# A change to a kernel

A Trainium2 kernel in raw Bass for eight cores. Each change is traced through the code before it is run; then its result is given, and at the end why.

## The inputs

From the reference program:

~~~python
kernel_name = 'mk_cond_resid_d2_seqx_r8_51d876'
~~~

The reference program's inputs, by name, type and shape, before any split over the cores:

~~~text
x: float32 [8, 128, 256]
cond_2048: float32 [8, 256]
L0_cond_Wq: float32 [128, 128]
L0_cond_Wo: float32 [128, 128]
L1_cond_ada_w: float32 [256, 1536]
L1_cond_ada_b: float32 [1536]
L1_cond_qkv_w: float32 [256, 6144]
L1_cond_qkv_b: float32 [6144]
L1_cond_out_w: float32 [2048, 256]
L1_cond_out_b: float32 [256]
L1_cond_ffn_w1: float32 [256, 1024]
L1_cond_ffn_b1: float32 [1024]
L1_cond_ffn_w2: float32 [1024, 256]
L1_cond_ffn_b2: float32 [256]
~~~

## The kernel

This version passes the check below. Parts that the changes do not touch are left out, as marked.

~~~python
from contextlib import ExitStack
import concourse.bass as bass
from concourse import mybir
F32 = mybir.dt.float32
F32R = mybir.dt.float32r
ALU = mybir.AluOpType
ACT = mybir.ActivationFunctionType
AX = mybir.AxisListType
P = 128
CORES = 8
T = 256
D = 128
NH0, DK = 8, 16
NH1, DH = 16, 128
DIM, INNER, MLP = T, NH1 * DH, 4 * T
KT = DIM // P
NEG = 1e30
LN_EPS = 1e-6
HEAD_ROWS = 32
MASK_ROW = DK
MAX_ROW = DK + 1
TILES = 2
TILE_HEADS = NH0 // TILES
HALF_SCALE1 = float(DH) ** -0.25
ROW = 32
ROWS = P // ROW
PAIRS = NH1 // 2
HPG = 4
GROUPS = NH1 // HPG
MB = MLP // P
AT = 4
V_STEPS = (0, 3, 5)
SPLIT_MB = MB - 2
FIRST_BUSY, LN_BUSY = 6, (4, 3)
X_IN, W_REP, ROLES = 0, T, T + TILES * P
FRONT = ROLES + 3
MASK, TEMB, ADA_B, QKV_B, B1 = 0, T, T + 2, T + 14, T + 62
TABLE = T + 70
def row_roles():
    import numpy as np
    t = np.zeros((P, 3), np.float32)
    for j in range(TILE_HEADS):
        o = j * HEAD_ROWS
        t[o:o + DK, 0] = DK ** -0.5
        t[o + MASK_ROW] = NEG, -NEG, 1.0
        t[o + MAX_ROW, 1] = 1.0
    return t
def build_program(nc, front, table, rows, wo_t, ada_w, w_qk, w_v, w_out, w_1, w_2, out):
    ctx = ExitStack()
    with ctx:
        def sb(name, shape, dt=F32):
            return ctx.enter_context(nc.sbuf_tensor(name, shape, dt))
        semaphores = {}
        def s(name):
            if name not in semaphores:
                semaphores[name] = ctx.enter_context(nc.semaphore("s_" + name))
            return semaphores[name]
# ... lines 58 to 67 left out
        ident = sb("ident", [P, P])
        ada = sb("ada", [P, 3, KT, 2 * DIM])
        temb_wide = sb("temb_wide", [P, KT, ROW])
        mod_rows = sb("mod_rows", [P, 2, P])
        gate_rows = sb("gate_rows", [P, 2, P])
        mod = sb("mod", [P, 8])
# ... lines 74 to 77 left out
        moments = sb("moments", [P, 2, 2])
        deviation = sb("deviation", [P, 2])
        rstd = sb("rstd", [P, 2])
# ... lines 81 to 83 left out
        left = sb("left", [P, TILES, T])
        right = sb("right", [P, TILES, T])
        left_max = sb("left_max", [P, TILES, T])
        max_cols = sb("max_cols", [P, TILES, 2, P])
# ... lines 88 to 92 left out
        w1 = exp0[:, 0:4, :, :].rearrange("p h k t -> p (h k t)").rearrange("p (k n) -> p k n", k=KT)
        w2 = exp0[:, 4:8, :, :].rearrange("p h k t -> p (h k t)").rearrange("p (m n) -> p m n", m=MB)
        wqk = sb("wqk", [P, PAIRS, KT, 4, DH])
# ... lines 96 to 105 left out
        x2 = sb("x2", [P, DIM])
        warm = sb("warm", [P, 4])
        xn = sb("xn", [P, DIM])
        x1 = sb("x1", [P, KT, D])
        x2_t = sb("x2_t", [P, KT, D])
        result = sb("result", [P, DIM])
        prob = sb("prob", [P, 2, 2, D])
        prob_t = sb("prob_t", [P, 2, 2 * D])
        at = sb("at", [P, AT, 2, D])
        x_gate = sb("x_gate", [P, DIM])
        x_base = sb("x_base", [P, DIM])
        hidden = sb("hidden", [P, MB, D])
        hidden_h = sb("hidden_h", [P, MB, D], F32R)
        hidden_l = sb("hidden_l", [P, MB, D], F32R)
        banks = [ctx.enter_context(nc.psum_tensor(f"bank{i}", [P, 512], F32)) for i in range(8)]
        bank_z, bank_values, bank_warm = banks[4:6], banks[6], banks[7]
        bank_sums, bank_context, bank_out0 = (banks[0], banks[4]), (banks[1], banks[5]), banks[6]
        bank_rows, bank_mod, bank_gates = (banks[0], banks[3], banks[0]), (banks[1], banks[5]), [banks[i] for i in (3, 4, 5, 7)]
        bank_x1 = banks[4:6]
        bank_qk = banks[0:2]
        bank_v = banks[2]
        bank_s = banks[3:5]
        bank_t, bank_o = (banks[5], banks[0]), banks[7]
        bank_a = [banks[6]] * (PAIRS - 2) + [banks[1], banks[2]]
        bank_x2 = banks[3:5]
        bank_h = [banks[i] for i in (0, 1, 2, 5)]
        bank_f = banks[6]
        def three(pe, dst, ah, al, bh, bl, start, stop):
            pe.matmul(dst, al, bh, start=start, stop=False)
            pe.matmul(dst, ah, bl, start=False, stop=False)
            return pe.matmul(dst, ah, bh, start=False, stop=stop)
        def ln_moments(dve, l, src, ready, count):
            dve.wait_ge(ready, count)
            dve.bn_stats(stats[:, l, :], src).then_inc(s(f"ln_sums{l}"), 1)
            dve.wait_ge(s(f"ln_sums{l}"), 1)
            dve.bn_aggr(moments[:, l, :], stats[:, l, :]).then_inc(s(f"ln_moments{l}"), 1)
        def ln_deviation(act, l):
            if l == 0:
                act.wait_ge(s("epsilon"), 1)
            act.wait_ge(s(f"ln_moments{l}"), 1)
            act.activation(deviation[:, l:l + 1], moments[:, l, 1:2], ACT.Sqrt, bias=epsilon[:, :]).then_inc(s(f"ln_deviation{l}"), 1)
        def ln_normal(dve, l, src):
            dve.wait_ge(s(f"ln_deviation{l}"), 1)
            dve.reciprocal(rstd[:, l:l + 1], deviation[:, l:l + 1]).then_inc(s(f"ln_rstd{l}"), 1)
            dve.wait_ge(s(f"ln_rstd{l}"), 1)
            dve.tensor_scalar(xn[:, :], src, moments[:, l, 0:1], rstd[:, l:l + 1],
                              ALU.subtract, ALU.mult).then_inc(s(f"ln_normal{l}"), 1)
        def ln_turn(pe, l, bank):
            pe.wait_ge(s(f"ln_normal{l}"), 1)
            for k in range(KT):
                pe.transpose(bank[k][:, 0:P], xn[:, k * P:(k + 1) * P], ident[:, :]).then_inc(s(f"ln_turned{l}"), 1)
        def ln_modulate_act(act, l, bank, dst):
            act.wait_ge(s("modulation"), l + 1)
            act.wait_ge(s(f"ln_turned{l}"), 1)
            act.activation(dst[:, 0, :], bank[0][:, 0:P], ACT.Identity, bias=mod[:, 4 * l:4 * l + 1],
                           scale=mod[:, 4 * l + 2:4 * l + 3]).then_inc(s(f"ln_modulated{l}"), 1)
        def ln_modulate_dve(dve, l, bank, dst):
            dve.wait_ge(s("modulation"), l + 1)
            dve.wait_ge(s(f"ln_turned{l}"), 2)
            dve.tensor_scalar(dst[:, 1, :], bank[1][:, 0:P], mod[:, 4 * l + 3:4 * l + 4], mod[:, 4 * l + 1:4 * l + 2],
                              ALU.mult, ALU.add).then_inc(s(f"ln_modulated{l}"), 1)
        blk = ctx.enter_context(nc.Block())
        @blk.sync
        def _(sp):
            def load_ada(part):
                sp.dma_start(ada[:, part, :, :].rearrange("p k n -> p (k n)"), ada_w[part]).then_inc(s(f"ld_ada{part}"), 16)
            def load_qk(p):
                sp.dma_start(wqk[:, p, :, :, :].rearrange("p k w n -> p (k w n)"), w_qk[p])\
                  .then_inc(s(f"ld_qk{p}"), 16)
            def load_chunk(what, g):
                dst = (wv if what == "v" else wo)[:, g, :, :].rearrange("p a n -> p (a n)")
                sp.dma_start(dst, (w_v if what == "v" else w_out)[g]).then_inc(s(f"ld_{what}{g}"), 16)
            sp.dma_start(head[:, :], front).then_inc(s("ld_front"), 16)
            sp.dma_start(tab[:, :], table).then_inc(s("ld_table"), 16)
            sp.wait_ge(s("ld_front"), 16)
            load_ada(0)
            sp.dma_start(w_o[:, :, :, :], wo_t).then_inc(s("ld_w_o"), 16)
            load_qk(0)
            load_ada(1)
            load_qk(1)
            load_chunk("v", 0)
            sp.dma_start(row_b[:, :, :].rearrange("p a n -> p (a n)"), rows).then_inc(s("ld_rows"), 16)
            load_chunk("o", 0)
            load_qk(2)
            load_chunk("v", 1)
            load_qk(3)
            load_chunk("o", 1)
            load_qk(4)
            load_chunk("v", 2)
            load_ada(2)
            sp.wait_ge(s("weighed"), 2)
            sp.wait_ge(s("qk_biased"), 2)
            sp.dma_start(w2.rearrange("p m n -> p (m n)"), w_2).then_inc(s("ld_w2"), 16)
            sp.wait_ge(s("qk_biased"), 3)
            load_qk(5)
            load_chunk("o", 2)
            sp.wait_ge(s("qk_biased"), 4)
            load_qk(6)
            load_chunk("v", 3)
            sp.wait_ge(s("qk_biased"), 5)
            load_qk(7)
            load_chunk("o", 3)
            sp.wait_ge(s("qk_biased"), 6)
            sp.dma_start(w1.rearrange("p k n -> p (k n)"), w_1).then_inc(s("ld_w1"), 16)
            sp.wait_ge(s("result"), 1)
            sp.dma_start(out, result[:, :]).then_inc(s("stored"), 16)
            sp.wait_ge(s("stored"), 16)
        @blk.gpsimd
        def _(pool):
            pool.memset(ident[:, :], 0.0).then_inc(s("zeroed"), 1)
            pool.memset(ones_c[:, :, :], 0.0).then_inc(s("zeroed"), 1)
            pool.wait_ge(s("zeroed"), 2)
            pool.affine_select(out=ident[:, :], in_=ident[:, :], compare_op=ALU.not_equal, fill=1.0, base=0,
                               pattern=[[-1, P]], channel_multiplier=1).then_inc(s("constants"), 1)
            for a in range(2):
                pool.memset(ones_c[:, a, 16 * a:16 * a + 16], 1.0).then_inc(s("constants"), 1)
            pool.memset(max_cols[:, :, :, :], 0.0).then_inc(s("max_columns_zeroed"), 1)
            pool.memset(v_cols[:, :, :, :, :], 0.0).then_inc(s("value_columns_zeroed"), 1)
            pool.memset(epsilon[:, :], LN_EPS).then_inc(s("epsilon"), 1)
            pool.wait_ge(s("ld_table"), 16)
            for l in range(2):
                last = pool.tensor_scalar(mod_b[:, 4 * l:4 * l + 4], tab[:, ADA_B + 6 * l:ADA_B + 6 * l + 4], 1.0, 0.0,
                                          ALU.mult, ALU.add)
            last.then_inc(s("mod_b_copied"), 1)
            pool.wait_ge(s("mod_b_copied"), 1)
            scales = mod_b[:, :].rearrange("p (l i) -> p l i", l=2)[:, :, 2:4]
            pool.tensor_scalar(scales, scales, 1.0, None, ALU.add).then_inc(s("mod_b"), 1)
            pool.tensor_scalar(temb_wide[:, :, :], temb[:, :].unsqueeze(2).to_broadcast([P, KT, ROW]), 1.0, None, ALU.mult)\
                .then_inc(s("temb_wide"), 1)
            pool.tensor_scalar(qk_b[:, :].rearrange("p (h w) -> p w h", w=2),
                               qkv_b[:, 0:2 * NH1].rearrange("p (w h) -> p w h", w=2), HALF_SCALE1, None, ALU.mult)                .then_inc(s("qk_bias"), 1)
            pool.wait_ge(s("ln_modulated0"), KT)
            pool.wait_ge(s("rows_read"), 2)
            pool.tensor_tensor(gate_rows[:, 1, :], gate_rows[:, 0, :], row_b[:, 1, :], ALU.mult).then_inc(s("gate_bias_rows"), 1)
            pool.wait_ge(s("gates"), ROWS)
            for g in range(GROUPS):
                pool.wait_ge(s(f"ld_o{g}"), 16)
                pool.tensor_tensor(wo[:, g, :, :], wo[:, g, :, :],
                                   gate_bc[:, 0, :].unsqueeze(1).to_broadcast([P, HPG, DIM]), ALU.mult)\
                    .then_inc(s("weights_gated"), 1)
            for i in range(SPLIT_MB // 2):
                two = slice(2 * i, 2 * i + 2)
                pool.wait_ge(s("w2_gated"), i + 1)
                pool.tensor_scalar(w2_h[:, two, :], w2[:, two, :], 1.0, 0.0, ALU.mult, ALU.add).then_inc(s("w2_high"), 1)
                pool.wait_ge(s("w2_high"), i + 1)
                pool.tensor_tensor(w2_l[:, two, :], w2[:, two, :], w2_h[:, two, :].bitcast(F32), ALU.subtract)\
                    .then_inc(s("w2_split"), 1)
            pool.wait_ge(s("ln_modulated1"), KT)
            pool.tensor_tensor(x_base[:, :], x_base[:, :], x2[:, :], ALU.add).then_inc(s("x_base"), 1)
        @blk.tensor
        def _(pe):
            def keep_busy(n, bank):
                for _ in range(n):
                    pe.matmul(bank[:, 0:P], ones, ones, start=True, stop=True)
            def queries(g):
                if g == 0:
                    pe.wait_ge(s("ld_front"), 16)
                pe.matmul(bank_z[g][:, 0:T], w_rep[:, g, :], x_in[:, :], start=True, stop=True).then_inc(s("queries"), 1)
            def values():
                for k in range(2):
                    mm = pe.matmul(bank_values[:, k * P:(k + 1) * P], x_in[:, k * P:(k + 1) * P], w_q,
                                   start=True, stop=True)
                mm.then_inc(s("values"), 1)
            def scores_qk(g):
                pe.wait_ge(s("right"), g + 1)
                for k in range(2):
                    for j in range(TILE_HEADS):
                        o = HEAD_ROWS * j
                        if g == 1 and k == 0 and j == 2:
                            pe.wait_ge(s("value_columns"), 1)
                        mm = pe.matmul(banks[TILE_HEADS * g + j][:, k * T:(k + 1) * T],
                                       left[o:o + MAX_ROW, g, k * P:(k + 1) * P], right[o:o + MAX_ROW, g, :],
                                       start=True, stop=True)
                        if k == 1:
                            mm.then_inc(s("scores_q"), 1)
            def max_rows(g):
                pe.wait_ge(s("row_max"), TILE_HEADS * (g + 1))
                if g == 0:
                    pe.wait_ge(s("constants"), 3)
                for k in range(2):
                    mm = pe.transpose(banks[TILE_HEADS * g][:, k * P:(k + 1) * P], max_cols[:, g, k, :], ident[:, :])
                mm.then_inc(s("max_rows"), 1)
            def scores_kq(g):
                pe.wait_ge(s("left_with_max"), g + 1)
                for k in range(2):
                    for j in range(TILE_HEADS):
                        o = HEAD_ROWS * j
                        mm = pe.matmul(banks[TILE_HEADS * g + j][:, k * T:(k + 1) * T],
                                       right[o:o + MAX_ROW + 1, g, k * P:(k + 1) * P],
                                       left_max[o:o + MAX_ROW + 1, g, :], start=True, stop=True)
                        if k == 1:
                            mm.then_inc(s("scores_k"), 1)
            def rows_of(part, last=True):
                if part == 0:
                    pe.wait_ge(s("temb_wide"), 1)
                pe.wait_ge(s(f"ld_ada{part}"), 16)
                for k in range(KT):
                    for j in range(ROWS):
                        mm = pe.matmul(bank_rows[part][ROW * j:ROW * (j + 1), 0:P], temb_wide[:, k, :],
                                       ada[:, part, k, j * P:(j + 1) * P], start=(k == 0), stop=(last and k == KT - 1))
                if last:
                    mm.then_inc(s("rows"), 1)
            def gate_rows_of():
                rows_of(1, last=False)
                pe.wait_ge(s("ld_rows"), 16)
                for j in range(ROWS):
                    mm = pe.matmul(bank_rows[1][ROW * j:ROW * (j + 1), 0:P], ones[ROW * j:ROW * j + 1, 0:ROW],
                                   row_b[ROW * j:ROW * j + 1, 0, :], start=False, stop=True)
                mm.then_inc(s("rows"), 1)
            def turn_modulation(l):
                pe.wait_ge(s("rows_read"), 1 if l == 0 else 3)
                pe.transpose(bank_mod[l][:, 0:P], mod_rows[:, l, :], ident[:, :]).then_inc(s("modulation_turned"), 1)
            def spread():
                pe.wait_ge(s("rows_read"), 2)
                pe.wait_ge(s("gate_bias_rows"), 1)
                for a in range(2):
                    for j in range(ROWS):
                        mm = pe.matmul(bank_gates[j][:, a * P:(a + 1) * P], ones[ROW * j:ROW * j + 1, :],
                                       gate_rows[ROW * j:ROW * j + 1, a, :], start=True, stop=True)
                mm.then_inc(s("spread"), 1)
            def weigh(bank, a, k, columns):
                for half in range(2):
                    for j in range(4):
                        h = 4 * a + j
                        mm = pe.matmul(bank[32 * j:32 * j + 32, 0:P], columns(k, h, half),
                                       exp0[:, h, k, half * P:(half + 1) * P],
                                       start=(k == 0 and half == 0), stop=(k == 1 and half == 1))
                return mm
            def sums(a):
                pe.wait_ge(s("exps"), TILE_HEADS * (a + 1))
                for k in range(2):
                    mm = weigh(bank_sums[a], a, k, lambda k, h, half: ones_c[:, half, :])
                mm.then_inc(s("summed"), 1)
            def context(a):
                for k in range(2):
                    mm = weigh(bank_context[a], a, k, lambda k, h, half: v_cols[:, k, h, half, :])
                mm.then_inc(s("weighed"), 1)
            def add_input():
                pe.wait_ge(s("exps"), NH0 - 1)
                pe.matmul(bank_out0[:, 0:T], ident[:, :], x_in[:, :], start=True, stop=False)
            def project(a):
                pe.wait_ge(s("normalised"), a + 1)
                if a == 0:
                    pe.wait_ge(s("ld_w_o"), 16)
                for half in range(2):
                    mm = pe.matmul(bank_out0[:, half * P:(half + 1) * P], w_o[:, a, half, :], context0[:, a, :],
                                   start=False, stop=(a == 1 and half == 1))
                mm.then_inc(s("projected"), 1)
            def busy_after(h, bank):
                pe.wait_ge(s("row_max"), h)
                keep_busy(2, bank)
            keep_busy(FIRST_BUSY, bank_warm)
            for g in range(TILES):
                queries(g)
            values()
            keep_busy(1, bank_warm)
            scores_qk(0)
            scores_qk(1)
            for h in range(TILE_HEADS - 1):
                busy_after(h + 1, banks[h])
            max_rows(0)
            keep_busy(2, banks[1])
            scores_kq(0)
            for h in range(TILE_HEADS + 1, NH0 - 1):
                busy_after(h + 1, banks[h])
            max_rows(1)
            keep_busy(2, banks[5])
            scores_kq(1)
            sums(0)
            context(0)
            add_input()
            sums(1)
            context(1)
            project(0)
            project(1)
            rows_of(0)
            gate_rows_of()
            turn_modulation(0)
            keep_busy(2, bank_warm)
            ln_turn(pe, 0, bank_x1)
            keep_busy(2, bank_warm)
            def project_qk(p):
                pe.wait_ge(s(f"ld_qk{p}"), 16)
                if p >= 2:
                    pe.wait_ge(s("qk_biased"), p - 1)
                for w in range(4):
                    for k in range(KT):
                        mm = pe.matmul(bank_qk[p % 2][:, w * D:(w + 1) * D], wqk[:, p, k, w, :], x1[:, k, :],
                                       start=(k == 0), stop=(k == KT - 1))
                mm.then_inc(s("qk_products"), 1)
            def project_v(g):
                pe.wait_ge(s(f"ld_v{g}"), 16)
                if g:
                    pe.wait_ge(s("v_read"), g)
                for k in range(KT):
                    mm = pe.matmul(bank_v[:, :], x1[:, k, :], wv[:, g, k, :], start=(k == 0), stop=(k == KT - 1))
                mm.then_inc(s("v_products"), 1)
            def scores(p):
                if p >= 2:
                    pe.wait_ge(s("exps1"), p - 1)
                pe.wait_ge(s("qk_biased"), p + 1)
                if p == 0:
                    pe.wait_ge(s("residuals"), ROWS)
                for a in range(2):
                    mm = pe.matmul(bank_s[p % 2][:, a * D:(a + 1) * D], qk[:, p % 2, 2 * a, :], qk[:, p % 2, 2 * a + 1, :],
                                   start=True, stop=True)
                mm.then_inc(s("scores"), 1)
            def turn(p):
                pe.wait_ge(s("probs"), p + 1)
                if 1 <= p < PAIRS - 1:
                    pe.wait_ge(s("probs_t"), p)
                for a in range(2):
                    mm = pe.transpose(bank_t[p // (PAIRS - 1)][:, a * D:(a + 1) * D], prob[:, p % 2, a, :], ident[:, :])
                mm.then_inc(s("probs_turned"), 1)
            def attend(p):
                pe.wait_ge(s("probs_t"), p + 1)
                pe.wait_ge(s("v_read"), p // 2 + 1)
                if p == 0:
                    pe.wait_ge(s("layer0_kept"), 1)
                if 0 < p < PAIRS - 2:
                    pe.wait_ge(s("attention"), p)
                for a in range(2):
                    j = 2 * (p % 2) + a
                    mm = pe.matmul(bank_a[p][:, a * D:(a + 1) * D], v_sb[:, (p // 2) % 2, j * DH:(j + 1) * DH],
                                   prob_t[:, p % 2, a * D:(a + 1) * D], start=True, stop=True)
                mm.then_inc(s("attended"), 1)
            def out_project(p):
                pe.wait_ge(s("attention"), p + 1)
                if p % 2 == 0:
                    pe.wait_ge(s("weights_gated"), p // 2 + 1)
                for a in range(2):
                    mm = pe.matmul(bank_o[:, 0:DIM], at[:, p % AT, a, :], wo[:, p // 2, 2 * (p % 2) + a, :],
                                   start=(p == 0 and a == 0), stop=(p == PAIRS - 1 and a == 1))
                mm.then_inc(s("out_products"), 1)
            pe.wait_ge(s("ln_modulated0"), KT)
            project_qk(0)
            project_qk(1)
            spread()
            project_v(0)
            scores(0)
            scores(1)
            for p in range(PAIRS - 2):
                project_qk(p + 2)
                turn(p)
                if p in V_STEPS:
# ... lines 451 to 463 left out
            out_project(PAIRS - 1)
            rows_of(2)
            turn_modulation(1)
            keep_busy(LN_BUSY[0], bank_h[1])
            ln_turn(pe, 1, bank_x2)
            keep_busy(LN_BUSY[1], bank_h[1])
            def ffn_in(m):
                if m == 0:
                    pe.wait_ge(s("ln_modulated1"), KT)
                    pe.wait_ge(s("ld_w1"), 16)
                if m >= len(bank_h):
                    pe.wait_ge(s("hidden"), m - len(bank_h) + 1)
                for k in range(KT):
                    mm = pe.matmul(bank_h[m % len(bank_h)][:, 0:D], w1[:, k, m * P:(m + 1) * P], x2_t[:, k, :],
                                   start=(k == 0), stop=(k == KT - 1))
                mm.then_inc(s("hidden_products"), 1)
            def ffn_out(m):
                start, stop = m == 0, m == MB - 1
                if m < SPLIT_MB:
                    pe.wait_ge(s("w2_split"), m // 2 + 1)
                    pe.wait_ge(s("hidden_low"), m + 1)
                    three(pe, bank_f[:, 0:DIM], hidden_h[:, m, :], hidden_l[:, m, :], w2_h[:, m, :], w2_l[:, m, :],
                          start, stop)
                else:
                    pe.wait_ge(s("w2_gated"), m // 2 + 1)
                    pe.wait_ge(s("hidden"), m + 1)
                    mm = pe.matmul(bank_f[:, 0:DIM], hidden[:, m, :], w2[:, m, :], start=start, stop=stop)
                if m == MB - 1:
                    mm.then_inc(s("ffn_products"), 1)
            for m in range(3):
                ffn_in(m)
            for m in range(MB):
                if m + 3 < MB:
                    ffn_in(m + 3)
                ffn_out(m)
        @blk.scalar
        def _(act):
            act.activation(warm[:, 0:1], ones[:, 0:1], ACT.Exp)
            for g in range(TILES):
                act.wait_ge(s("left"), g + 1)
                act.activation(right[:, g, :], left[:, g, :], ACT.Identity, bias=role[:, 1:2], scale=role[:, 0:1])\
                   .then_inc(s("right"), 1)
            def exponentials(h):
                act.wait_ge(s("scores_k"), h + 1)
                act.activation(exp0[:, h, :, :].rearrange("p k t -> p (k t)"), banks[h][:, :], ACT.Exp)\
                   .then_inc(s("exps"), 1)
            def value_columns():
                act.wait_ge(s("values"), 1)
                act.wait_ge(s("value_columns_zeroed"), 1)
                v = bank_values[:, 0:2 * P].rearrange("p (k h e) -> p k h e", k=2, h=NH0)
                for half in range(2):
                    for k in range(2):
                        last = act.activation(v_cols[:, k, :, half, 16 * half:16 * half + 16], v[:, k, :, :], ACT.Copy)
                last.then_inc(s("value_columns"), 1)
            value_columns()
            for h in range(NH0):
                exponentials(h)
            def read_rows(part, dst):
                act.wait_ge(s("rows"), part + 1)
                act.activation(dst, bank_rows[part][:, 0:P], ACT.Copy).then_inc(s("rows_read"), 1)
            act.activation(warm[:, 2:3], ones[:, 0:1], ACT.Sqrt)
            read_rows(0, mod_rows[:, 0, :])
            ln_deviation(act, 0)
            ln_modulate_act(act, 0, bank_x1, x1)
            read_rows(1, gate_rows[:, 0, :])
            act.activation(warm[:, 0:1], ones[:, 0:1], ACT.Exp)
            act.activation(xm[:, :], bank_out0[:, 0:T], ACT.Copy).then_inc(s("layer0_kept"), 1)
            act.wait_ge(s("spread"), 1)
            for j in range(ROWS):
                act.activation(gate_bc[:, j // 2, j % 2 * P:(j % 2 + 1) * P], bank_gates[j][:, 0:P], ACT.Copy)\
                   .then_inc(s("gates"), 1)
            def softmax_exp(p):
                act.wait_ge(s("row_max1"), p + 1)
                if p >= 2:
                    act.wait_ge(s("probs_turned"), p - 1)
                    act.wait_ge(s("inverse_sums1"), p - 1)
                for a in range(2):
                    last = act.activation(prob[:, p % 2, a, :], bank_s[p % 2][:, a * D:(a + 1) * D], ACT.Exp,
                                          bias=nmax1[:, p % 2, a:a + 1], scale=1.0, accum_out=sum1[:, p % 2, a:a + 1])
                last.then_inc(s("exps1"), 1)
            def values_out(g):
                act.wait_ge(s("v_products"), g + 1)
                if g >= 2:
                    act.wait_ge(s("attended"), 2 * (g - 1))
                act.activation(v_sb[:, g % 2, :], bank_v[:, :], ACT.Copy).then_inc(s("v_read"), 1)
            def probs_out(p):
                act.wait_ge(s("probs_turned"), p + 1)
                if p >= 2:
                    act.wait_ge(s("attended"), p - 1)
                act.activation(prob_t[:, p % 2, :], bank_t[p // (PAIRS - 1)][:, 0:2 * D], ACT.Copy).then_inc(s("probs_t"), 1)
# ... lines 554 to 562 left out
                softmax_exp(p + 2)
            probs_out(PAIRS - 1)
            act.activation(warm[:, 3:4], ones[:, 0:1], ACT.Sqrt)
            read_rows(2, mod_rows[:, 1, :])
            ln_deviation(act, 1)
            act.activation(warm[:, 1:2], nmax1[:, 0, 0:1], ACT.Gelu)
            ln_modulate_act(act, 1, bank_x2, x2_t)
            for m in range(MB):
                act.wait_ge(s("hidden_products"), m + 1)
                act.activation(hidden[:, m, :], bank_h[m % len(bank_h)][:, 0:D], ACT.Gelu,
                               bias=tab[:, B1 + m:B1 + m + 1], scale=1.0).then_inc(s("hidden"), 1)
        @blk.vector
        def _(dve):
            def left_operand(g):
                dve.wait_ge(s("queries"), g + 1)
                dve.scalar_tensor_tensor(left[:, g, :], bank_z[g][:, 0:T], role[:, 2:3], mask_bc[:, :], ALU.add, ALU.mult)\
                   .then_inc(s("left"), 1)
            def row_max(h):
                g, j = divmod(h, TILE_HEADS)
                if h == 0:
                    dve.wait_ge(s("max_columns_zeroed"), 1)
                dve.wait_ge(s("scores_q"), h + 1)
                dve.tensor_reduce(max_cols[:, g, :, HEAD_ROWS * j + MAX_ROW],
                                  banks[h][:, :].rearrange("p (k t) -> p k t", k=2), AX.X, ALU.max, negate=True)\
                   .then_inc(s("row_max"), 1)
            def left_with_max(g):
                dve.wait_ge(s("max_rows"), g + 1)
                dve.tensor_tensor(left_max[:, g, :], banks[TILE_HEADS * g][:, 0:T], left[:, g, :], ALU.add)\
                   .then_inc(s("left_with_max"), 1)
            def divide(a):
                dve.wait_ge(s("summed"), a + 1)
                dve.reciprocal(inv_sum0[:, a, :], bank_sums[a][:, 0:P]).then_inc(s("inverse_sums"), 1)
                dve.wait_ge(s("inverse_sums"), a + 1)
                dve.wait_ge(s("weighed"), a + 1)
                dve.tensor_tensor(context0[:, a, :], bank_context[a][:, 0:P], inv_sum0[:, a, :], ALU.mult)\
                   .then_inc(s("normalised"), 1)
            def modulation(l):
                dve.wait_ge(s("modulation_turned"), l + 1)
                if l == 0:
                    dve.wait_ge(s("mod_b"), 1)
                dve.tensor_tensor(mod[:, 4 * l:4 * l + 4], bank_mod[l][:, 0:P].rearrange("p (j r) -> p j r", j=ROWS)[:, :, 0],
                                  mod_b[:, 4 * l:4 * l + 4], ALU.add).then_inc(s("modulation"), 1)
            dve.wait_ge(s("ld_table"), 16)
            for g in range(TILES):
                left_operand(g)
            for h in range(TILE_HEADS + 1):
                row_max(h)
            left_with_max(0)
            for h in range(TILE_HEADS + 1, NH0):
                row_max(h)
            left_with_max(1)
            divide(0)
            divide(1)
            ln_moments(dve, 0, bank_out0[:, 0:T], s("projected"), 2)
            ln_normal(dve, 0, bank_out0[:, 0:T])
            modulation(0)
            ln_modulate_dve(dve, 0, bank_x1, x1)
            def qk_biased(p):
                dve.wait_ge(s("qk_products"), p + 1)
                if p >= 2:
                    dve.wait_ge(s("scores"), p - 1)
                if p == 0:
                    dve.wait_ge(s("qk_bias"), 1)
                dve.scalar_tensor_tensor(qk[:, p % 2, :, :], bank_qk[p % 2][:, :].rearrange("p (w n) -> p w n", w=4), HALF_SCALE1,
                                         qk_b[:, 4 * p:4 * p + 4].unsqueeze(2).to_broadcast([P, 4, D]), ALU.mult, ALU.add)                   .then_inc(s("qk_biased"), 1)
            def softmax_max(p):
                dve.wait_ge(s("scores"), p + 1)
                if p >= 2:
                    dve.wait_ge(s("exps1"), p - 1)
                dve.tensor_reduce(nmax1[:, p % 2, :], bank_s[p % 2][:, 0:2 * D].rearrange("p (a t) -> p a t", a=2),
                                  AX.X, ALU.max, negate=True).then_inc(s("row_max1"), 1)
            def softmax_divide(p):
                dve.wait_ge(s("exps1"), p + 1)
                dve.reciprocal(inv1[:, p % 2, :], sum1[:, p % 2, :]).then_inc(s("inverse_sums1"), 1)
                dve.wait_ge(s("inverse_sums1"), p + 1)
                dve.tensor_tensor(prob[:, p % 2, :, :], prob[:, p % 2, :, :],
                                  inv1[:, p % 2, :].unsqueeze(2).to_broadcast([P, 2, D]), ALU.mult)\
                   .then_inc(s("probs"), 1)
            def attention_biased(p):
                dve.wait_ge(s("attended"), p + 1)
                if p >= AT:
                    dve.wait_ge(s("out_products"), p - AT + 1)
                dve.tensor_tensor(at[:, p % AT, :, :], bank_a[p][:, 0:2 * D].rearrange("p (a n) -> p a n", a=2),
                                  qkv_b[:, 2 * NH1 + 2 * p:2 * NH1 + 2 * p + 2].unsqueeze(2).to_broadcast([P, 2, D]),
                                  ALU.add).then_inc(s("attention"), 1)
            def gate_w2(i):
                if i == 0:
                    dve.wait_ge(s("ld_w2"), 16)
                two = slice(2 * i, 2 * i + 2)
                dve.tensor_tensor(w2[:, two, :], w2[:, two, :], gate_bc[:, 1, :].unsqueeze(1).to_broadcast([P, 2, DIM]),
                                  ALU.mult).then_inc(s("w2_gated"), 1)
            def residuals():
                dve.wait_ge(s("layer0_kept"), 1)
                for j in range(ROWS):
                    half = slice(j % 2 * P, (j % 2 + 1) * P)
                    dve.wait_ge(s("gates"), j + 1)
                    dve.tensor_tensor((x_gate if j < 2 else x_base)[:, half], bank_gates[j][:, P:2 * P], xm[:, half], ALU.add)\
                       .then_inc(s("residuals"), 1)
# ... lines 661 to 668 left out
            for p in range(PAIRS - 2):
                if p:
                    qk_biased(p + 2)
                if 1 <= p <= MB // 2:
                    gate_w2(p - 1)
                softmax_max(p + 2)
                attention_biased(p)
                softmax_divide(p + 2)
            attention_biased(PAIRS - 2)
            attention_biased(PAIRS - 1)
            dve.wait_ge(s("out_products"), PAIRS)
            dve.tensor_tensor(x2[:, :], bank_o[:, 0:DIM], x_gate[:, :], ALU.add).then_inc(s("attention_out"), 1)
            ln_moments(dve, 1, x2[:, :], s("attention_out"), 1)
            ln_normal(dve, 1, x2[:, :])
            modulation(1)
            ln_modulate_dve(dve, 1, bank_x2, x2_t)
            for m in range(SPLIT_MB):
                dve.wait_ge(s("hidden"), m + 1)
                dve.tensor_copy(hidden_h[:, m, :], hidden[:, m, :]).then_inc(s("hidden_high"), 1)
                dve.wait_ge(s("hidden_high"), m + 1)
                dve.tensor_tensor(hidden_l[:, m, :], hidden[:, m, :], hidden_h[:, m, :].bitcast(F32), ALU.subtract)\
                   .then_inc(s("hidden_low"), 1)
            dve.wait_ge(s("ffn_products"), 1)
            dve.wait_ge(s("x_base"), 1)
            dve.tensor_tensor(result[:, :], bank_f[:, 0:DIM], x_base[:, :], ALU.add).then_inc(s("result"), 1)
def lay_out(inputs):
    import numpy as np
# ... lines 696 to 701 left out
    for half in range(2):
# ... lines 703 to 728 left out
def kernel(**inputs):
# ... lines 730 to 734 left out
    aps = {n: nc.dram_tensor(n + "_dram", a.shape, mybir.dt.from_np(a.dtype), kind="ExternalInput").ap()
           for n, a in cores[0].items()}
    aps["out"] = nc.dram_tensor("out_dram", (D, DIM), F32, kind="ExternalOutput").ap()
# ... lines 738 to 742 left out
~~~

## The check

Each version is built for the chip and then run in the instruction-level simulator with its race detector on. The run must end, and the outputs must be finite and agree with the reference within bounds. A version can fail by a data race, a semaphore race, a deadlock, NaN or inf, wrong values, a read of memory that it has not written, or a refusal by the build. The simulator fills memory that was never written with NaN and refuses most reads of bytes that still belong to an earlier tile.

## Change 1, to the kernel above

~~~diff
--- before.py
+++ after.py
@@ -21,6 +21,7 @@
 MAX_ROW = DK + 1
 TILES = 2
 TILE_HEADS = NH0 // TILES
+SETS = (0, 4), (4, 2), (6, 2)
 HALF_SCALE1 = float(DH) ** -0.25
 ROW = 32
 ROWS = P // ROW
@@ -120,7 +121,7 @@
         banks = [ctx.enter_context(nc.psum_tensor(f"bank{i}", [P, 512], F32)) for i in range(8)]
         bank_z, bank_values, bank_warm = banks[4:6], banks[6], banks[7]
         bank_sums, bank_context, bank_out0 = (banks[0], banks[4]), (banks[1], banks[5]), banks[6]
-        bank_rows, bank_mod, bank_gates = (banks[0], banks[3], banks[0]), (banks[1], banks[5]), [banks[i] for i in (3, 4, 5, 7)]
+        bank_rows, bank_mod, bank_gates = (banks[6], banks[3], banks[0]), (banks[2], banks[5]), [banks[i] for i in (3, 4, 5, 7)]
         bank_x1 = banks[4:6]
         bank_qk = banks[0:2]
         bank_v = banks[2]
@@ -148,22 +149,24 @@
             dve.wait_ge(s(f"ln_deviation{l}"), 1)
             dve.reciprocal(rstd[:, l:l + 1], deviation[:, l:l + 1]).then_inc(s(f"ln_rstd{l}"), 1)
             dve.wait_ge(s(f"ln_rstd{l}"), 1)
-            dve.tensor_scalar(xn[:, :], src, moments[:, l, 0:1], rstd[:, l:l + 1],
-                              ALU.subtract, ALU.mult).then_inc(s(f"ln_normal{l}"), 1)
+            for k in range(KT):
+                half = slice(k * P, (k + 1) * P)
+                dve.tensor_scalar(xn[:, half], src[:, half], moments[:, l, 0:1], rstd[:, l:l + 1],
+                                  ALU.subtract, ALU.mult).then_inc(s(f"ln_normal{l}"), 1)
         def ln_turn(pe, l, bank):
-            pe.wait_ge(s(f"ln_normal{l}"), 1)
             for k in range(KT):
+                pe.wait_ge(s(f"ln_normal{l}"), k + 1)
                 pe.transpose(bank[k][:, 0:P], xn[:, k * P:(k + 1) * P], ident[:, :]).then_inc(s(f"ln_turned{l}"), 1)
-        def ln_modulate_act(act, l, bank, dst):
+        def ln_modulate_act(act, l, k, bank, dst):
             act.wait_ge(s("modulation"), l + 1)
-            act.wait_ge(s(f"ln_turned{l}"), 1)
-            act.activation(dst[:, 0, :], bank[0][:, 0:P], ACT.Identity, bias=mod[:, 4 * l:4 * l + 1],
-                           scale=mod[:, 4 * l + 2:4 * l + 3]).then_inc(s(f"ln_modulated{l}"), 1)
-        def ln_modulate_dve(dve, l, bank, dst):
+            act.wait_ge(s(f"ln_turned{l}"), k + 1)
+            act.activation(dst[:, k, :], bank[k][:, 0:P], ACT.Identity, bias=mod[:, 4 * l + k:4 * l + k + 1],
+                           scale=mod[:, 4 * l + 2 + k:4 * l + 3 + k]).then_inc(s(f"ln_modulated{l}_{k}"), 1)
+        def ln_modulate_dve(dve, l, k, bank, dst):
             dve.wait_ge(s("modulation"), l + 1)
-            dve.wait_ge(s(f"ln_turned{l}"), 2)
-            dve.tensor_scalar(dst[:, 1, :], bank[1][:, 0:P], mod[:, 4 * l + 3:4 * l + 4], mod[:, 4 * l + 1:4 * l + 2],
-                              ALU.mult, ALU.add).then_inc(s(f"ln_modulated{l}"), 1)
+            dve.wait_ge(s(f"ln_turned{l}"), k + 1)
+            dve.tensor_scalar(dst[:, k, :], bank[k][:, 0:P], mod[:, 4 * l + 2 + k:4 * l + 3 + k], mod[:, 4 * l + k:4 * l + k + 1],
+                              ALU.mult, ALU.add).then_inc(s(f"ln_modulated{l}_{k}"), 1)
         blk = ctx.enter_context(nc.Block())
         @blk.sync
         def _(sp):
@@ -234,7 +237,7 @@
                 .then_inc(s("temb_wide"), 1)
             pool.tensor_scalar(qk_b[:, :].rearrange("p (h w) -> p w h", w=2),
                                qkv_b[:, 0:2 * NH1].rearrange("p (w h) -> p w h", w=2), HALF_SCALE1, None, ALU.mult)                .then_inc(s("qk_bias"), 1)
-            pool.wait_ge(s("ln_modulated0"), KT)
+            pool.wait_ge(s("ln_modulated0_1"), 1)
             pool.wait_ge(s("rows_read"), 2)
             pool.tensor_tensor(gate_rows[:, 1, :], gate_rows[:, 0, :], row_b[:, 1, :], ALU.mult).then_inc(s("gate_bias_rows"), 1)
             pool.wait_ge(s("gates"), ROWS)
@@ -250,7 +253,7 @@
                 pool.wait_ge(s("w2_high"), i + 1)
                 pool.tensor_tensor(w2_l[:, two, :], w2[:, two, :], w2_h[:, two, :].bitcast(F32), ALU.subtract)\
                     .then_inc(s("w2_split"), 1)
-            pool.wait_ge(s("ln_modulated1"), KT)
+            pool.wait_ge(s("ln_modulated1_0"), 1)
             pool.tensor_tensor(x_base[:, :], x_base[:, :], x2[:, :], ALU.add).then_inc(s("x_base"), 1)
         @blk.tensor
         def _(pe):
@@ -268,35 +271,46 @@
                 mm.then_inc(s("values"), 1)
             def scores_qk(g):
                 pe.wait_ge(s("right"), g + 1)
-                for k in range(2):
-                    for j in range(TILE_HEADS):
-                        o = HEAD_ROWS * j
-                        if g == 1 and k == 0 and j == 2:
-                            pe.wait_ge(s("value_columns"), 1)
-                        mm = pe.matmul(banks[TILE_HEADS * g + j][:, k * T:(k + 1) * T],
-                                       left[o:o + MAX_ROW, g, k * P:(k + 1) * P], right[o:o + MAX_ROW, g, :],
-                                       start=True, stop=True)
-                        if k == 1:
-                            mm.then_inc(s("scores_q"), 1)
-            def max_rows(g):
-                pe.wait_ge(s("row_max"), TILE_HEADS * (g + 1))
-                if g == 0:
+                for two in ((0, 1), (2, 3)):
+                    if g == 1 and two[0] == 2:
+                        pe.wait_ge(s("value_columns"), 1)
+                    for k in range(2):
+                        for j in two:
+                            o = HEAD_ROWS * j
+                            mm = pe.matmul(banks[TILE_HEADS * g + j][:, k * T:(k + 1) * T],
+                                           left[o:o + MAX_ROW, g, k * P:(k + 1) * P], right[o:o + MAX_ROW, g, :],
+                                           start=True, stop=True)
+                            if k == 1:
+                                mm.then_inc(s("scores_q"), 1)
+            def max_rows(i):
+                first, n = SETS[i]
+                g, o = first // TILE_HEADS, HEAD_ROWS * (first % TILE_HEADS)
+                m = HEAD_ROWS * n
+                pe.wait_ge(s("row_max"), first + n)
+                if i == 0:
                     pe.wait_ge(s("constants"), 3)
                 for k in range(2):
-                    mm = pe.transpose(banks[TILE_HEADS * g][:, k * P:(k + 1) * P], max_cols[:, g, k, :], ident[:, :])
+                    mm = pe.matmul(banks[first][o:o + m, k * P:(k + 1) * P], max_cols[:, g, k, o:o + m], ident[:, :],
+                                   start=True, stop=True)
                 mm.then_inc(s("max_rows"), 1)
-            def scores_kq(g):
-                pe.wait_ge(s("left_with_max"), g + 1)
-                for k in range(2):
-                    for j in range(TILE_HEADS):
-                        o = HEAD_ROWS * j
-                        mm = pe.matmul(banks[TILE_HEADS * g + j][:, k * T:(k + 1) * T],
-                                       right[o:o + MAX_ROW + 1, g, k * P:(k + 1) * P],
-                                       left_max[o:o + MAX_ROW + 1, g, :], start=True, stop=True)
-                        if k == 1:
-                            mm.then_inc(s("scores_k"), 1)
+            def scores_kq(i):
+                first, n = SETS[i]
+                pe.wait_ge(s("left_with_max"), i + 1)
+                if i == 2:
+                    pe.wait_ge(s("rows_read"), 1)
+                for two in range(first, first + n, 2):
+                    for k in range(2):
+                        for h in range(two, two + 2):
+                            g, j = divmod(h, TILE_HEADS)
+                            o = HEAD_ROWS * j
+                            mm = pe.matmul(banks[h][:, k * T:(k + 1) * T],
+                                           right[o:o + MAX_ROW + 1, g, k * P:(k + 1) * P],
+                                           left_max[o:o + MAX_ROW + 1, g, :], start=True, stop=True)
+                            if k == 1:
+                                mm.then_inc(s("scores_k"), 1)
             def rows_of(part, last=True):
                 if part == 0:
+                    pe.wait_ge(s("row_max"), NH0 - 1)
                     pe.wait_ge(s("temb_wide"), 1)
                 pe.wait_ge(s(f"ld_ada{part}"), 16)
                 for k in range(KT):
@@ -366,21 +380,24 @@
             max_rows(0)
             keep_busy(2, banks[1])
             scores_kq(0)
-            for h in range(TILE_HEADS + 1, NH0 - 1):
+            for h in range(TILE_HEADS, TILE_HEADS + 2):
                 busy_after(h + 1, banks[h])
-            max_rows(1)
-            keep_busy(2, banks[5])
-            scores_kq(1)
+                if h == 5:
+                    max_rows(1)
+                    scores_kq(1)
+            rows_of(0)
+            max_rows(2)
+            keep_busy(2, banks[7])
+            scores_kq(2)
             sums(0)
             context(0)
+            turn_modulation(0)
             add_input()
             sums(1)
             context(1)
             project(0)
             project(1)
-            rows_of(0)
             gate_rows_of()
-            turn_modulation(0)
             keep_busy(2, bank_warm)
             ln_turn(pe, 0, bank_x1)
             keep_busy(2, bank_warm)
@@ -392,6 +409,14 @@
                     for k in range(KT):
                         mm = pe.matmul(bank_qk[p % 2][:, w * D:(w + 1) * D], wqk[:, p, k, w, :], x1[:, k, :],
                                        start=(k == 0), stop=(k == KT - 1))
+                mm.then_inc(s("qk_products"), 1)
+            def project_first_qk():
+                pe.wait_ge(s("ld_qk0"), 16)
+                for k in range(KT):
+                    pe.wait_ge(s(f"ln_modulated0_{k}"), 1)
+                    for w in range(4):
+                        mm = pe.matmul(bank_qk[0][:, w * D:(w + 1) * D], wqk[:, 0, k, w, :], x1[:, k, :],
+                                       start=(k == 0 and w == 0), stop=(k == KT - 1 and w == 3))
                 mm.then_inc(s("qk_products"), 1)
             def project_v(g):
                 pe.wait_ge(s(f"ld_v{g}"), 16)
@@ -437,8 +462,7 @@
                     mm = pe.matmul(bank_o[:, 0:DIM], at[:, p % AT, a, :], wo[:, p // 2, 2 * (p % 2) + a, :],
                                    start=(p == 0 and a == 0), stop=(p == PAIRS - 1 and a == 1))
                 mm.then_inc(s("out_products"), 1)
-            pe.wait_ge(s("ln_modulated0"), KT)
-            project_qk(0)
+            project_first_qk()
             project_qk(1)
             spread()
             project_v(0)
@@ -467,10 +491,16 @@
             keep_busy(LN_BUSY[0], bank_h[1])
             ln_turn(pe, 1, bank_x2)
             keep_busy(LN_BUSY[1], bank_h[1])
+            def first_ffn_in():
+                pe.wait_ge(s("ld_w1"), 16)
+                for k in range(KT):
+                    pe.wait_ge(s(f"ln_modulated1_{k}"), 1)
+                    for m in range(len(bank_h)):
+                        mm = pe.matmul(bank_h[m][:, 0:D], w1[:, k, m * P:(m + 1) * P], x2_t[:, k, :],
+                                       start=(k == 0), stop=(k == KT - 1))
+                        if k == KT - 1:
+                            mm.then_inc(s("hidden_products"), 1)
             def ffn_in(m):
-                if m == 0:
-                    pe.wait_ge(s("ln_modulated1"), KT)
-                    pe.wait_ge(s("ld_w1"), 16)
                 if m >= len(bank_h):
                     pe.wait_ge(s("hidden"), m - len(bank_h) + 1)
                 for k in range(KT):
@@ -490,11 +520,10 @@
                     mm = pe.matmul(bank_f[:, 0:DIM], hidden[:, m, :], w2[:, m, :], start=start, stop=stop)
                 if m == MB - 1:
                     mm.then_inc(s("ffn_products"), 1)
-            for m in range(3):
-                ffn_in(m)
+            first_ffn_in()
             for m in range(MB):
-                if m + 3 < MB:
-                    ffn_in(m + 3)
+                if 0 < m <= MB - len(bank_h):
+                    ffn_in(m + len(bank_h) - 1)
                 ffn_out(m)
         @blk.scalar
         def _(act):
@@ -516,15 +545,16 @@
                         last = act.activation(v_cols[:, k, :, half, 16 * half:16 * half + 16], v[:, k, :, :], ACT.Copy)
                 last.then_inc(s("value_columns"), 1)
             value_columns()
-            for h in range(NH0):
-                exponentials(h)
             def read_rows(part, dst):
                 act.wait_ge(s("rows"), part + 1)
                 act.activation(dst, bank_rows[part][:, 0:P], ACT.Copy).then_inc(s("rows_read"), 1)
+            for h in range(NH0):
+                exponentials(h)
+                if h == 2:
+                    read_rows(0, mod_rows[:, 0, :])
             act.activation(warm[:, 2:3], ones[:, 0:1], ACT.Sqrt)
-            read_rows(0, mod_rows[:, 0, :])
             ln_deviation(act, 0)
-            ln_modulate_act(act, 0, bank_x1, x1)
+            ln_modulate_act(act, 0, 0, bank_x1, x1)
             read_rows(1, gate_rows[:, 0, :])
             act.activation(warm[:, 0:1], ones[:, 0:1], ACT.Exp)
             act.activation(xm[:, :], bank_out0[:, 0:T], ACT.Copy).then_inc(s("layer0_kept"), 1)
@@ -566,7 +596,7 @@
             read_rows(2, mod_rows[:, 1, :])
             ln_deviation(act, 1)
             act.activation(warm[:, 1:2], nmax1[:, 0, 0:1], ACT.Gelu)
-            ln_modulate_act(act, 1, bank_x2, x2_t)
+            ln_modulate_act(act, 1, 1, bank_x2, x2_t)
             for m in range(MB):
                 act.wait_ge(s("hidden_products"), m + 1)
                 act.activation(hidden[:, m, :], bank_h[m % len(bank_h)][:, 0:D], ACT.Gelu,
@@ -585,9 +615,12 @@
                 dve.tensor_reduce(max_cols[:, g, :, HEAD_ROWS * j + MAX_ROW],
                                   banks[h][:, :].rearrange("p (k t) -> p k t", k=2), AX.X, ALU.max, negate=True)\
                    .then_inc(s("row_max"), 1)
-            def left_with_max(g):
-                dve.wait_ge(s("max_rows"), g + 1)
-                dve.tensor_tensor(left_max[:, g, :], banks[TILE_HEADS * g][:, 0:T], left[:, g, :], ALU.add)\
+            def left_with_max(i):
+                first, n = SETS[i]
+                g, o = first // TILE_HEADS, HEAD_ROWS * (first % TILE_HEADS)
+                m = HEAD_ROWS * n
+                dve.wait_ge(s("max_rows"), i + 1)
+                dve.tensor_tensor(left_max[o:o + m, g, :], banks[first][o:o + m, 0:T], left[o:o + m, g, :], ALU.add)\
                    .then_inc(s("left_with_max"), 1)
             def divide(a):
                 dve.wait_ge(s("summed"), a + 1)
@@ -608,15 +641,17 @@
             for h in range(TILE_HEADS + 1):
                 row_max(h)
             left_with_max(0)
-            for h in range(TILE_HEADS + 1, NH0):
+            for h in range(TILE_HEADS + 1, NH0 - 1):
                 row_max(h)
             left_with_max(1)
+            row_max(NH0 - 1)
+            left_with_max(2)
             divide(0)
+            modulation(0)
             divide(1)
             ln_moments(dve, 0, bank_out0[:, 0:T], s("projected"), 2)
-            ln_normal(dve, 0, bank_out0[:, 0:T])
-            modulation(0)
-            ln_modulate_dve(dve, 0, bank_x1, x1)
+            ln_normal(dve, 0, bank_out0)
+            ln_modulate_dve(dve, 0, 1, bank_x1, x1)
             def qk_biased(p):
                 dve.wait_ge(s("qk_products"), p + 1)
                 if p >= 2:
@@ -679,9 +714,9 @@
             dve.wait_ge(s("out_products"), PAIRS)
             dve.tensor_tensor(x2[:, :], bank_o[:, 0:DIM], x_gate[:, :], ALU.add).then_inc(s("attention_out"), 1)
             ln_moments(dve, 1, x2[:, :], s("attention_out"), 1)
-            ln_normal(dve, 1, x2[:, :])
             modulation(1)
-            ln_modulate_dve(dve, 1, bank_x2, x2_t)
+            ln_normal(dve, 1, x2)
+            ln_modulate_dve(dve, 1, 0, bank_x2, x2_t)
             for m in range(SPLIT_MB):
                 dve.wait_ge(s("hidden"), m + 1)
                 dve.tensor_copy(hidden_h[:, m, :], hidden[:, m, :]).then_inc(s("hidden_high"), 1)
~~~

### Trace

1. The diff, hunk by hunk.
 - `SETS` is added: (first, n) = (0,4), (4,2), (6,2).
 - `bank_rows[0]` moves from banks[0] to banks[6], and `bank_mod[0]` from banks[1] to banks[2].
 - `ln_normal` writes `xn` in two halves, so `ln_normal{l}` reaches 2. `ln_turn` waits per half. The modulate helpers take `k`, and `ln_modulated{l}` becomes `ln_modulated{l}_{k}`.
 - The pool waits are renamed to `ln_modulated0_1` and `ln_modulated1_0`.
 - `scores_qk` goes by pairs of heads. `max_rows` becomes a matmul per set into partitions o:o+m of `banks[first]`. `scores_kq` goes by set, with a wait on `rows_read` for i == 2.
 - `rows_of(0)` waits on `row_max` 7.
 - PE order: `rows_of(0)` goes between `scores_kq(1)` and `max_rows(2)`, and `turn_modulation(0)` after `context(0)`.
 - `project_first_qk` and `first_ffn_in` loop k outside.
 - ACT runs `read_rows(0)` after exponential 2. DVE splits `left_with_max` into three sets and moves `modulation`.

2. `ln_normal`/`ln_turn`: `src[:, half]` gets `bank_out0` or `x2`, each with at least 256 columns. For k=0 PE waits for 1 and reads xn 0:128, and for k=1 it waits for 2 and reads 128:256. One DVE queue makes both increments, in order. Layer 0 has ACT on k=0 and DVE on k=1; layer 1 has them swapped. Mod column 4l+k is the bias and 4l+2+k the scale, as before for each half. This closes.

3. Pool waits: in layer 0, `ln_modulated0_1` comes from DVE and `rows_read` 2 still guards `gate_rows`. In layer 1, `ln_modulated1_0` comes from DVE, after `attention_out` was waited on there, so x2 has been written. No old semaphore name is left in the printed lines.

4. `scores_qk`: the increments run over heads 0,1,2,3, then 4,5,6,7, so `row_max(h)` waiting for h+1 gets its own head. Head 6 uses banks[6], which held `values`; for g=1 the `value_columns` wait precedes that pair. Banks 4 and 5 held z, and `right` 2 implies that `left` 2 has been read. These reads are ordered.

5. `max_rows` as a matmul: the lhsT `max_cols[:, g, k, o:o+m]` is [128, m] and ident is [128,128], so the output is m × 128. For i=0, o=0 and m=128. For i=1, o=0 and m=64 into banks[4][0:64]. For i=2, o=64 and m=64 into banks[6][64:128, 0:256]. Start partitions 0 and 64 are legal column tile positions. Columns 17, 49 (heads 4, 5) and 81, 113 (heads 6, 7) are written by `row_max`. Set 1 waits for 6 and reads columns 0:64 only, so the later writes at 81 and 113 do not meet it.

6. `left_with_max(i)` uses the same partitions in PSUM and SBUF, 0:128, 0:64 or 64:128. `scores_kq` then reads `left_max` rows only of its own set's heads. Set 1 heads use o=0 and 32, set 2 heads 64 and 96. Shapes and ownership agree.

7. Does the new position of `rows_of(0)` hit live data in banks[6]? It writes `bank_rows[part][ROW * j:ROW * (j + 1), 0:P]`, which is banks[6] partitions 0:128, columns 0:128. Head 6's scores were there. `pe.wait_ge(s("row_max"), NH0 - 1)` is 7, so heads 0 to 6 have been reduced. The write itself is safe. Its completion raises `rows` to 1.

8. Who touches banks[6] next? ACT does `act.wait_ge(s("rows"), part + 1)` and copies `bank_rows[0][:, 0:P]` into `mod_rows`, after exponentials 0, 1, 2. PE's next call is `max_rows(2)`: first = 6, waiting on `row_max` 8, and writing banks[6][64:128, 0:128] and then [64:128, 128:256] with start=True. The first of these is exactly the upper half of what ACT must read, the j=2 and j=3 rows (the scales).

9. Is `max_rows(2)` ordered after that ACT read by some other path? Its only wait is `row_max` 8. The eighth increment is `row_max(7)` on DVE, which follows `left_with_max(1)`. That waits for `max_rows` 2, raised by PE before `rows_of(0)`. `row_max(7)` itself waits for `scores_q` 8, which is also earlier PE work. None of these includes `rows_read`. The wait `pe.wait_ge(s("rows_read"), 1)` sits in `scores_kq(2)`, two calls later, so it guards only the scores.

10. The machine's course: PE streams 8 row matmuls and may go straight into `max_rows(2)` once head 7 is reduced. ACT may still be in exponential 1 or 2 or just starting the copy. PE's write and ACT's read of partitions 64 to 127, columns 0 to 127 are unordered. If PE is first, `mod_rows` partitions 64 to 127 receive max rows in place of modulation scales. The Trainium skill's PSUM page also says that two engines on one bank × quadrant at once raise a collision. `left_with_max(2)` on DVE reads banks[6][64:128] with no order against the ACT copy either.

11. Deadlock before that? ACT reaches `read_rows(0)` after `scores_k` 3, given by `scores_kq(0)`. `rows_of(0)` needs `row_max` 7, which DVE gives after `left_with_max(0)`. `scores_kq(2)` needs `rows_read` 1, which ACT gives. No cycle is seen.

12. `turn_modulation(0)` writes banks[2]: `sums(0)` waited for `exps` 4, so exponential 2 has read that bank. `modulation(0)` reads it before any `ln_modulated0_*`, hence before `project_v(0)`. `add_input` waits for `exps` 7, so bank 6 is free there. The part 1 rows in banks[3] follow exponential 3.

13. `project_first_qk`: only k=0, w=0 has start. By the PSUM page it clears the whole bank's bits, so w=1..3 overwrite at k=0 and add at k=1. `first_ffn_in` covers m=0..3 in four separate banks; the loop then gives `ffn_in` 4 to 7 at m=1..4. Banks 0 and 5 were read by `read_rows(2)` and `modulation(1)` before `ln_modulated1_0`. Both close.

14. Weighing: one fault is found, the unordered PE write of `max_rows(2)` against ACT's `read_rows(0)` in banks[6][64:128, 0:128], with the DVE read in the same bank behind it. The missing order is there on every schedule, so a race detector should report it; wrong scales would be the consequence without one. No build refusal was found in the printed lines (`kernel` and `lay_out` are partly left out). The forecast is a data race.

Verdict before the run: it fails with a data race (chance of passing: 4 in 100).

### Result

The version failed with a data race.

~~~text
PsumBankConflict: PSUM bank conflict (core 0): Activation READ(bank6) and the earlier PE WRITE(bank6) both use PSUM bank 6, partitions 64-95, and nothing orders them: the earlier instruction is PE instruction #65 and engine Activation is only synchronized with PE instructions through #63.
Prior Instruction I-217 :  PE Matmult out=[dt.float32@bank6_set+32896:[[512, 64], [1, 128]]] in=[dt.float32@ident_set:[[128, 128], [1, 128]], dt.float32@max_cols_set+448:[[512, 128], [1, 64]]] start_tensor_calc=True stop_tensor_calc=True tile_size=(128, 64) tile_position=(0, 64)  update:S[s_max_rows]++1
Current Instruction I-658 : ACT Activation wait:S[s_rows]>=1 out=[dt.float32@mod_rows_set:[[256, 128], [1, 128]]] in=[dt.float32@bank6_set:[[512, 128], [1, 128]], 0, 1, 0] func=ActivationFunctionType.Copy  update:S[s_rows_read]++1
~~~

## Trying a fix

Steps 8 to 10: PE I-217, `max_rows(2)`, is unordered with ACT I-658, `read_rows(0)`; move the `rows_read` wait before it. Likewise `ln_turned0` 1 now proves only half of `ln_normal`: the `xm` copy needs `ln_normal0` KT against DVE's second read of bank 6.

~~~diff
--- before.py
+++ after.py
@@ -288,4 +288,6 @@
                 m = HEAD_ROWS * n
                 pe.wait_ge(s("row_max"), first + n)
+                if i == 2:
+                    pe.wait_ge(s("rows_read"), 1)
                 if i == 0:
                     pe.wait_ge(s("constants"), 3)
@@ -297,6 +299,4 @@
                 first, n = SETS[i]
                 pe.wait_ge(s("left_with_max"), i + 1)
-                if i == 2:
-                    pe.wait_ge(s("rows_read"), 1)
                 for two in range(first, first + n, 2):
                     for k in range(2):
@@ -558,4 +558,5 @@
             read_rows(1, gate_rows[:, 0, :])
             act.activation(warm[:, 0:1], ones[:, 0:1], ACT.Exp)
+            act.wait_ge(s("ln_normal0"), KT)
             act.activation(xm[:, :], bank_out0[:, 0:T], ACT.Copy).then_inc(s("layer0_kept"), 1)
             act.wait_ge(s("spread"), 1)
~~~

ACT's row copy now precedes `max_rows(2)`, and through `max_rows` 3 also the DVE read. ACT can supply `rows_read` 1 from `scores_kq(0)` and `rows_of(0)`, both earlier on PE, so no cycle arises. `ln_normal0` reaches 2 without needing the `xm` copy. What remains at risk is another bank conflict opened by the reordered calls, or the single start flag in `project_first_qk`. The printed orders seem to cover both, so a pass is likely. Chance of passing: 87 in 100.

The patched version passed the check.

The run confirms that the patched version passes, though it was not run on a chip. It does not prove the `ln_normal0` hunk, which no run tested alone. The patch cures the reported conflict by moving one wait. It gives up the overlap of `max_rows(2)` and `keep_busy(2, banks[7])` with ACT's row copy; the change's new order stays. For the `xm` copy, waiting for `ln_turned0` KT would also serve.

## Why change 1 failed

The deciding rule is that of the Trainium skill's PSUM page: two engines in one bank and quadrant at once collide, whatever columns they touch, so a run on a chip could go wrong too. The matmul in the message is the k=1 one of `max_rows(2)`, at columns 128 to 255, beside the columns that ACT reads. The k=0 one before it is just as unordered, and it writes the very columns that ACT reads, so it can replace the scales without any collision. Before the change `rows_of(0)` used banks[0] and came after `project(1)`, hence after both `max_rows`. The next write to that bank, in `project_qk(0)`, waited for `ln_modulated0`, which followed ACT's read.

The trace in hindsight. The forecast was right, by the right cause: steps 8 and 9 decided it.

Step 2 is false where it ends "This closes." Splitting `ln_normal0` left a second bank 6 hazard. ACT's `ln_modulate_act` needs only `ln_turned0` 1, hence `ln_normal0` 1 of 2, and `rows` 2 precedes `ln_turn`. ACT's `xm` copy can thus read `bank_out0` while DVE reads its second half. The patched version adds `act.wait_ge(s("ln_normal0"), KT)`. The earlier kernel's single `ln_normal0` increment covered both halves. Step 14's "one fault is found" therefore undercounts; the failing run stopped before it could show this one, and no run had the first fault mended and this one left.

Step 10's DVE read of bank 6 is ordered in the patched version, since `max_rows` 3 now comes after `rows_read` 1.

To carry over. When a PSUM result moves to another bank or an operation is split in two, list every engine's next access to that bank and check that a wait before that access, not a call later, covers the other engines' last accesses, reads and writes alike.
